# A change to a kernel

A Trainium2 kernel in raw Bass. Each change is traced through the code before it is run; then its result is given, and at the end why.

## The inputs

From the reference program:

~~~python
kernel_name = 'mk_seq_postln_d1_jaxref_r8_20e676'
_drawn_inputs = setup_inputs
def setup_inputs(seed: int=0):
    np.random.seed(seed)
    _w = jnp.asarray
    def _L0_attn_setup():
        import jax, jax.numpy as jnp
        import numpy as np
        N_HEAD = 32
        ROPE_BASE = 10000.0
        def _rope_cos_sin(T, n_elem, dtype):
            theta = 1.0 / ROPE_BASE ** (jnp.arange(0, n_elem, 2, dtype=dtype) / n_elem)
            seq_idx = jnp.arange(T, dtype=dtype)
            idx_theta = jnp.outer(seq_idx, theta)
            idx_theta2 = jnp.concatenate([idx_theta, idx_theta], axis=-1)
            return (jnp.cos(idx_theta2), jnp.sin(idx_theta2))
        def _apply_rope(x, cos, sin):
            d2 = x.shape[-1] // 2
            rot = jnp.concatenate([-x[..., d2:], x[..., :d2]], axis=-1)
            return x * cos + rot * sin
        key = jax.random.key(seed)
        k1, k2, k3, k4 = jax.random.split(key, 4)
        B, T, C = (1, 256, 512)
        s_in = 1.0 / np.sqrt(C)
        return {'x': jax.random.normal(k1, (B, T, C), jnp.float32), 'w_attn': jax.random.normal(k2, (3 * C, C), jnp.float32) * s_in, 'w_proj': jax.random.normal(k3, (C, C), jnp.float32) * s_in, 'adapter_wte': jax.random.normal(k4, (10, C), jnp.float32), 'gating': jnp.ones((1,), jnp.float32)}
    _L0_attn_in = _L0_attn_setup()
    def _L0_ffn_setup():
        import jax, jax.numpy as jnp
        import numpy as np
        TOP_K = 2
        SCALING = 32.0 / 64.0
        key = jax.random.key(seed)
        ks = jax.random.split(key, 6)
        Bsz, S, Din, Dout, R, E = (4, 256, 512, 512, 64, 16)
        x = jax.random.normal(ks[0], (Bsz, S, Din), dtype=jnp.float32)
        base_w = jax.random.normal(ks[1], (Dout, Din), dtype=jnp.float32) * 0.02
        base_b = jax.random.normal(ks[2], (Dout,), dtype=jnp.float32) * 0.02
        A = jax.random.normal(ks[3], (R, Din), dtype=jnp.float32) * (1.0 / np.sqrt(Din))
        B = jax.random.normal(ks[4], (E, Dout, R), dtype=jnp.float32) * 0.02
        router_w = jax.random.normal(ks[5], (E, Din), dtype=jnp.float32) * 0.02
        return {'x': x, 'base_w': base_w, 'base_b': base_b, 'A': A, 'B': B, 'router_w': router_w}
    _L0_ffn_in = _L0_ffn_setup()
    _d = {'L0_attn_x': _L0_attn_in['x'], 'L0_attn_w_attn': _L0_attn_in['w_attn'], 'L0_attn_w_proj': _L0_attn_in['w_proj'], 'L0_attn_adapter_wte': _L0_attn_in['adapter_wte'], 'L0_attn_gating': _L0_attn_in['gating'], 'L0_ffn_base_w': _L0_ffn_in['base_w'], 'L0_ffn_base_b': _L0_ffn_in['base_b'], 'L0_ffn_A': _L0_ffn_in['A'], 'L0_ffn_B': _L0_ffn_in['B'], 'L0_ffn_router_w': _L0_ffn_in['router_w']}
    _x0 = _d['L0_attn_x']
    _d['L0_attn_x'] = jax.random.normal(jax.random.fold_in(jax.random.key(seed), 1), (2, 1024, 512), dtype=_x0.dtype)
    del _x0
    return _d
def setup_inputs(seed=0):
    import zlib
    import numpy as np
    out = dict(_drawn_inputs(seed))
    spreads = {}
    factors = {'L0_ffn_base_b': 3.179}
    for name, (base, spread) in spreads.items():
        noise = np.random.default_rng([zlib.crc32(name.encode()), seed]).standard_normal(out[name].shape)
        drawn = base * np.exp(spread * noise) if base else spread * noise
        out[name] = jnp.asarray(drawn.astype(out[name].dtype))
    for name, factor in factors.items():
        out[name] = (out[name] * factor).astype(out[name].dtype)
    return out
~~~

## The kernel

This version passes the check below. Parts that the changes do not touch are left out, as marked.

~~~python
from contextlib import ExitStack
import concourse.bass as bass
from concourse import mybir
F32 = mybir.dt.float32
F32R = mybir.dt.float32r
I32 = mybir.dt.int32
ALU = mybir.AluOpType
ACT = mybir.ActivationFunctionType
AX = mybir.AxisListType
NB, T, C, H = 2, 1024, 512, 32
HD = C // H
J = 10
E, R = 16, 64
P = 128
CC = C // P
TT = 512
NTT = T // TT
BANK = 512
HG = 4
GB = H // HG
G = NB * GB
QT = T // P
PARTS = 2
TERMS = [(0, 0), (1, 0), (0, 1)]
KR = len(TERMS) * HD
KX = KR + 2
HALF = P // 2
NEG = -3.0e38
VW = 32
# ... lines 30 to 34 left out
MAX_BANKS = [
# ... lines 36 to 41 left out
    [(6, 0, 4)],
    [(7, 0, 4)],
# ... lines 44 to 79 stand in the diff
    return LAST_COPY_AT if g == G - 1 else COPY_AT
def norm_chunk(g):
    return LAST_NORM_CHUNK if g == G - 1 else NORM_CHUNK
SLOTS = NMX + 3
def place_slots():
    first, norm_at, calc_at, rows_at, slot, tiles = [], [], None, None, 0, 0
    for c in range(SCORE_BANKS):
        first.append(slot)
# ... lines 88 to 100 stand in the diff
def max_tile(slot):
    n = LEAD + slot - sum(a < slot for a in NORM_AT) - (ROWS_AT < slot)
    return 1 + n // NMX, n % NMX
def held(g, slot):
    if slot in NORM_AT:
        return g + NORM_OF[NORM_AT.index(slot)][0] >= 0
    return g + (1 if slot == ROWS_AT else max_tile(slot)[0]) < G
PRO = NMX + 1 + LEAD
USE0 = [PRO]
for _g in range(G):
    USE0.append(USE0[-1] + sum(held(_g, n) for n in range(SLOTS)))
MAX_TOTAL = USE0[G] + 1
def use_of(g, slot):
    return USE0[g] + sum(held(g, n) for n in range(slot))
def norm_use(g, i):
# ... lines 116 to 138 stand in the diff
CW = [("w_projT", 0), ("base_wT", 0), ("B_T", 0), ("B_T", CC)]
def runs(pick):
# ... lines 141 to 148 left out
LOADS = 2 * (len(runs(0)) + len(runs(1)))
SOFT_ORDER = [(0, 0), (1, 0), (0, 1), (2, 0), (1, 1), (3, 0), (2, 1), (3, 1)]
SOFT_STEPS = (1, 4)
SOFT_TILE = 4 * sum(SOFT_STEPS)
# ... lines 153 to 159 stand in the diff
    with eng.Fori(0, NTC // 2 - 3) as i:
# ... lines 161 to 164 left out
def build(nc, d):
    with ExitStack() as ctx:
        def sem(name):
            return ctx.enter_context(nc.semaphore(name))
        def psum(name, cols, dt=F32):
            return ctx.enter_context(nc.psum_tensor(name, [P, cols], dt))
        def sb(stack, name, shape, dt=F32):
            return stack.enter_context(nc.sbuf_tensor(name, shape, dt))
# ... lines 173 to 177 left out
        mx = [sb(ctx, f"mx{i}", [P, 2, HG, QT]) for i in range(3)]
# ... lines 179 to 181 left out
        v_all = sb(ctx, "v_all", [P, G, QT, HG * HD])
# ... lines 183 to 211 left out
        bc = ctx.enter_context(ExitStack())
# ... lines 213 to 223 left out
        qs, ks = [None] * 3, [None] * 3
        for i in range(3):
            qs[i] = sb(bc, f"qs{i}", [P, 2, T], F32R)
            ks[i] = sb(bc, f"ks{i}", [P, 2, T], F32R)
        vb = [sb(bc, f"vb{i}", [P, QT, HG, VW]) for i in range(3)]
# ... lines 229 to 235 stand in the diff
            return (flat if flat.dtype == dt else flat.bitcast(dt))[:, i * C:(i + 1) * C]
        yth, ytl = ([rows_of(qs[2], 2 * n + i).rearrange("p (c n) -> p c n", c=CC) for i in range(2)] for n in range(2))
        gth, gtl = (ks[2][:, i].rearrange("p (c n) -> p c n", c=8) for i in range(2))
# ... lines 239 to 255 left out
        with ExitStack() as b:
            pt = [sb(b, f"pt{i}", [P, HG, BANK]) for i in range(PT_BUFS)]
# ... lines 258 to 267 left out
        def half(i, dt=None):
            return bank[i // 2][:, 512 * (i % 2):512 * (i % 2) + 512]
        def max_out(use):
            if use >= USE0[G - 1]:
                return half(X_BANK if use < USE0[G] else FF_BANK[1])
            if EARLY[1] <= use <= NMX:
# ... lines 274 to 279 stand in the diff
            return not isinstance(value, int) or value > 0
# ... lines 281 to 283 left out
        def S(name):
            if name not in s:
                s[name] = sem(name)
            return s[name]
# ... lines 288 to 308 left out
        def slot_of(g):
            return 2 * g % 3
        def issue_group(eng, g, slot, done):
            for dst, src, pick in ((qs[slot], q_parts, 0), (ks[slot], k_parts, 1)):
                heads = src[g * HG:(g + 1) * HG].rearrange("(r a) s d t -> a s d r t", a=2)
                for r, n, p0 in runs(pick):
                    for par in range(2):
                        r0 = HALF * par + HD * r
# ... lines 317 to 319 left out
        def _(sp):
# ... lines 321 to 354 left out
            def load_ones(slots, done):
                sp.wait_ge(S("ones_set"), 1)
                for i in slots:
                    for par in range(2):
                        r0 = HALF * par
                        sp.dma_start(ks[i][r0 + KR:r0 + KX].rearrange("s r (q t) -> s (r q) t", t=P).bitcast(F32),
                                     ones[:].bitcast(F32)).then_inc(S(done), 16)
            def store_max(g, use):
                sp.wait_ge(S("max_read"), reads_before(use) + 1)
                for par in range(2):
                    r0 = HALF * par
# ... lines 366 to 399 left out
                sp.dma_start(wst[n], d[name].rearrange("(c p) n -> p c n", p=P)[:, k0:k0 + CC]).then_inc(S(f"cw{n}_ld"), 16)
# ... lines 401 to 410 stand in the diff
                    sp.wait_ge(S("max_read"), reads_before(MAX_TOTAL))
                    sp.dma_start(ar_raw, d["arT"].rearrange("(c p) n -> p c n", p=P)).then_inc(S("ar_ld"), 16)
# ... lines 413 to 419 stand in the diff
                    store_max(g + 1, use_of(g, ROWS_AT))
# ... lines 421 to 425 left out
            def store_out(t, m):
                sp.wait_ge(S("out_built"), t + 1)
# ... lines 428 to 434 stand in the diff
                    load_xin(j + 1, 1 - m)
# ... lines 436 to 441 left out
        def _(gp):
            gp.nop().then_inc(S("y_added"), HEAD["y_added"])
            gp.memset(ones[:].bitcast(F32), 1.0).then_inc(S("ones_set"), 1)
            gp.nop().then_inc(S("part_low"), HEAD["part_low"])
            def remainder(tau, j):
                gp.wait_ge(S("part_high"), 4 * tau + j + 1)
                gp.tensor_tensor(part[j % 2][:, 1], rope[j % 2][:], part[j % 2][:, 0], ALU.subtract).then_inc(S("part_low"), 1)
# ... lines 449 to 455 stand in the diff
                                 rden[:, q0:q0 + nq].unsqueeze(3).to_broadcast([P, nq, HG, HD]), ALU.mult).then_inc(S("y_divided"), 1)
                gp.wait_ge(S("y_divided"), k + 1)
                ydst = y_all[:, g, q0:q0 + nq].rearrange("p q n -> p (q n)")
                gp.tensor_tensor(ydst, ydst, ynew[:, q0:q0 + nq].rearrange("p q h e -> p (q h e)"),
# ... lines 460 to 466 stand in the diff
            for tau in range(TILES):
                for j in range(NU):
                    remainder(tau, j)
            gp.wait_ge(S("unit_full"), HEAD["unit_full"] + NU * TILES)
            gp.wait_ge(S("value_read"), HEAD["value_read"] + NV * (TILES - 1))
            for i in range(3):
                gp.memset(vb[i][:, :, :, HD:HD + 1], 1.0).then_inc(S("v_set"), 1)
                gp.memset(vb[i][:, :, :, HD + 1:VW], 0.0).then_inc(S("v_set"), 1)
# ... lines 475 to 501 stand in the diff
                    if HG * (st - 1) < norm_chunk(g)[1] <= HG * st and g < G - 1:
                        normalise(g, 0)
                if g == G - 1:
# ... lines 505 to 511 stand in the diff
                    gp.wait_ge(S("out_built"), t - 1)
                if isinstance(t, int) and t == 0:
                    gp.wait_ge(S("bias_ld"), 16)
                gp.tensor_tensor(xb[m], x1[m], bias[:], ALU.add).then_inc(S("x1_biased"), 1)
            def expand(t, m):
                gp.wait_ge(S("combine"), t + 1)
                gp.wait_ge(S("hidden"), t + 1)
                if ahead(t - 1):
                    gp.wait_ge(S("g_transposed"), t - 1)
                gp.tensor_tensor(gbuf[m][:], comb[m][:].unsqueeze(2).to_broadcast([P, E, R]),
                                 hr[m][:].unsqueeze(1).to_broadcast([P, E, R]), ALU.mult).then_inc(S("g_built"), 1)
# ... lines 523 to 530 left out
        def _(act):
# ... lines 532 to 615 left out
                    to_groups(11, y_out(3))
# ... lines 617 to 623 stand in the diff
            def copy_out(g, i):
# ... lines 625 to 631 stand in the diff
                bb, qt = t >> 3, t & 7
                if not isinstance(t, int):
                    bb = nc.s_assert_within(bb, 0, NB - 1, skip_runtime_bounds_check_because="t < NB * QT")
# ... lines 635 to 637 left out
            def hi_x(t, m):
                act.wait_ge(S("x1_transposed"), t + 1)
                act.copy(x_parts(t, m)[0].rearrange("p c n -> p (c n)"), x_bank(t)).then_inc(S("x1_high"), 1)
# ... lines 641 to 647 left out
            def router_exp(t, m):
                act.wait_ge(S("router_neg_max"), t + 1)
                act.copy(hr[m][:], router_bank(t)[:, 0:R]).then_inc(S("hidden"), 1)
                act.activation(ex[m][:], router_bank(t)[:, R:R + E], ACT.Exp, bias=sm[:, 8 + 2 * m:9 + 2 * m], scale=1.0,
                               accum_out=sm[:, 9 + 2 * m:10 + 2 * m]).then_inc(S("router_exp"), 1)
# ... lines 653 to 661 stand in the diff
                            copy_out(g + back, i)
                    n, k = g * SCORE_BANKS + c, NS * g + st
# ... lines 664 to 674 left out
                    if g == G - 1 and c == ROUTER_EXP_AT:
                        router_exp(0, 0)
# ... lines 677 to 686 stand in the diff
                act.copy(WEIGHTS[3][0], wst[3]).then_inc(S("b_high"), 1)
# ... lines 688 to 694 stand in the diff
                    hi_x(1, 1)
# ... lines 696 to 710 left out
                if not sure and j == 3:
                    act.wait_ge(S("y_added"), HEAD["y_added"] + len(NORM) * G)
# ... lines 713 to 716 left out
        def _(ve):
# ... lines 718 to 792 left out
            def soft_scale(tau, a_):
                m, n = 4 * tau + a_, SOFT_TILE * tau + soft_before(a_, 1)
                ve.wait_ge(S("adapter_exp"), m + 1)
                ve.tensor_reduce(asum[:, 1], asb[a_ % 2][:], AX.X, ALU.add).then_inc(S("adapter_step"), 1)
# ... lines 797 to 799 left out
                ve.tensor_scalar(asum[:, 3], asum[:, 2], gate[:, 0:1], None, ALU.mult).then_inc(S("adapter_step"), 1)
                ve.wait_ge(S("adapter_step"), n + 3)
                ve.tensor_tensor(pa[a_][:], asb[a_ % 2][:], asum[:, 3].unsqueeze(2).to_broadcast([P, H, J]),
                                 ALU.mult).then_inc(S("adapter_step"), 1)
            def max_bank(g, w, use):
                pr, par, pieces = max_of(w)
# ... lines 806 to 811 stand in the diff
                    if k0 + nk == qt + 1:
                        last = ve.tensor_tensor_reduce(blk, blk, cmask[:, BANK - nk * P:], 1.0, NEG, ALU.add, ALU.max,
                                                       mx[m][:, 0, h, qt:qt + 1])
                    else:
                        last = ve.tensor_reduce(mx[m][:, 1, h, qt:qt + 1], blk, AX.X, ALU.max)
# ... lines 817 to 822 stand in the diff
                ve.wait_ge(S("max_joined"), g + 1)
                rows = mall[:].rearrange("p (a n) -> p a n", a=2)
                ve.tensor_scalar(mneg[:, :, 0], rows, -1.0, None, ALU.mult).then_inc(S("max_neg_high"), 1)
                ve.wait_ge(S("max_neg_high"), g + 1)
                ve.scalar_tensor_tensor(out=mneg[:, :, 1], in0=rows, scalar=-1.0, in1=mneg[:, :, 0],
                                        op0=ALU.mult, op1=ALU.subtract).then_inc(S("max_negated"), 1)
            def copy_rows(g, use):
                ve.wait_ge(S("max_full"), use + 1)
                ve.tensor_copy(mrow[g % 3][:], max_out(use)[0:2 * HG * QT, 0:P]
                               ).then_inc(S("max_read"), 1)
# ... lines 833 to 868 left out
            def invert(g, i):
                q0, nq = NORM[i]
                k = len(NORM) * g + i
# ... lines 872 to 878 stand in the diff
                for slot in range(SLOTS if g < G - 1 else 0):
                    if slot == CALC_AT and g + 1 < G:
                        max_rows(g + 1, use_of(g, slot))
# ... lines 882 to 888 stand in the diff
                    else:
                        n, w = max_tile(slot)
# ... lines 891 to 896 left out
            def split(n):
                ve.wait_ge(S(f"cw{n}_ld"), 16)
                ve.tensor_copy(WEIGHTS[n][0], wst[n]).then_inc(S("cweight_high"), 1)
                ve.wait_ge(S("cweight_high"), 1)
# ... lines 901 to 910 stand in the diff
                ve.wait_ge(S("b_high"), 1)
                ve.tensor_tensor(WEIGHTS[3][1], wst[3], WEIGHTS[3][0], ALU.subtract).then_inc(S("b_low"), 1)
            def hi_y(t, m):
                ve.wait_ge(S("y_transposed"), t + 1)
                ve.tensor_copy(yth[m].rearrange("p c n -> p (c n)"), half(Y_BANK)).then_inc(S("y_high"), 1)
# ... lines 916 to 983 left out
            def route(t, m):
# ... lines 985 to 1031 left out
                ve.tensor_scalar(comb[m][:], rt[:, 5], sm[:, 68:69], 0.5, ALU.mult, ALU.mult).then_inc(S("combine"), 1)
# ... lines 1033 to 1039 left out
            ve.wait_ge(S("score_full"), (G - 1) * SCORE_BANKS)
# ... lines 1041 to 1048 left out
            invert(G - 1, 0)
            first_b_high()
# ... lines 1051 to 1057 stand in the diff
                if not sure and j == NTC + 1:
                    lo_g(j - 2)
# ... lines 1060 to 1083 left out
        def _(pe):
# ... lines 1085 to 1155 left out
            def a_trans(tau, a_, w):
                out = v_use(tau, w)
                pe.wait_ge(S("adapter_step"), SOFT_TILE * tau + soft_before(a_, 1) + SOFT_STEPS[1])
                src = pa[a_][:].rearrange("p h j -> p (h j)")
# ... lines 1160 to 1168 left out
            def free_bank(use):
                if use >= USE0[G - 1]:
                    pe.wait_ge(S("max_read"), reads_before(MAX_TOTAL))
                    pe.wait_ge(S("out_copied"), NORM_USES.index(use))
                elif use < EARLY[1]:
                    if use >= 2:
                        pe.wait_ge(S("max_read"), use - 1)
                elif use < NMX + 1:
                    n = use - EARLY[1]
                    if n >= MAX_BUFS:
                        pe.wait_ge(S("max_read"), use - MAX_BUFS + 1)
                    elif LATE_BANKS[n] < 2:
                        pe.wait_ge(S("unit_read"), HEAD["unit_read"] + 4 * (NU * TILES - 1))
                elif use <= NMX + MAX_BUFS:
# ... lines 1183 to 1194 stand in the diff
                    pe.wait_ge(S("ones0_ld"), 16 * 2)
                if g == 1 and c == 0:
                    pe.wait_ge(S("ones_ld"), 16 * 4)
# ... lines 1198 to 1210 stand in the diff
                    col += nk * P
                last.then_inc(S("max_full"), 1)
            def group_max(g, w, use):
                if w == 0:
                    pe.wait_ge(S(f"qk{g % 3}"), 16 * LOADS * (g // 3 + 1))
# ... lines 1216 to 1218 left out
            def trans_rows(g, use):
# ... lines 1220 to 1223 left out
                pe.transpose(out[0:2 * HG * QT, 0:P], mneg[:].rearrange("p a s n -> p (a s n)").bitcast(F32),
                             ident[:]).then_inc(S("max_full"), 1)
            early = [0]
            def early_max():
                w = early[0]
                if w == 0:
                    pe.wait_ge(S("qk_early"), 16 * LOADS)
# ... lines 1231 to 1297 left out
            def trans_out(g, i):
                q0, nq = NORM[i]
# ... lines 1300 to 1302 left out
                out = free_bank(norm_use(g, i))
# ... lines 1304 to 1325 stand in the diff
                for c in range(SCORE_BANKS):
                    if g == 0 and c in LEAD_CHUNKS:
# ... lines 1328 to 1330 left out
                    for slot in range(slots[c], slots[c + 1]):
# ... lines 1332 to 1336 left out
                        elif slot == ROWS_AT:
# ... lines 1338 to 1344 stand in the diff
                        back, i = NORM_OF[norm_chunk(g).index(c)]
# ... lines 1346 to 1393 left out
            def ar(t, m, parts=range(CC)):
# ... lines 1395 to 1401 left out
                if isinstance(t, int) and t == 1:
                    pe.wait_ge(S("exp_done"), G * SCORE_BANKS)
# ... lines 1404 to 1410 left out
            def first_tiles(c):
                if c == X_AT:
                    t_x(0, 0)
                if c in ROUTER_AT:
                    half_ = ROUTER_AT.index(c)
# ... lines 1416 to 1418 left out
                for t in range(2):
                    if c == Y_AT[t]:
                        t_y(t, t)
                    if c in PROJ_AT[t]:
# ... lines 1423 to 1433 stand in the diff
                if ahead(t):
                    pe.wait_ge(S("g_low"), t)
                else:
                    pe.wait_ge(S("exp_done"), G * SCORE_BANKS)
# ... lines 1438 to 1441 left out
            def base(t, m):
                if ahead(t - 1):
                    pe.wait_ge(S("ff_summed"), t - 1)
                elif isinstance(t, int) and t == 0:
                    pe.wait_ge(S("y_copied"), len(NORM) * G)
                else:
                    pe.wait_ge(S("out_copied"), len(NORM) * G)
# ... lines 1449 to 1502 left out
def kernel(L0_attn_x, L0_attn_w_attn, L0_attn_w_proj, L0_attn_adapter_wte, L0_attn_gating, L0_ffn_base_w,
# ... lines 1504 to 1509 left out
    qk = w[:2 * C].reshape(2, 2, 16, 2, 8, C).transpose(0, 1, 3, 2, 4, 5).reshape(2 * C, C)
# ... lines 1511 to 1530 left out
~~~

## The check

Each version is built for the chip and then run in the instruction-level simulator with its race detector on. The run must end, and the outputs must be finite and agree with the reference within bounds. A version can fail by a data race, a semaphore race, a deadlock, NaN or inf, wrong values, a read of memory that it has not written, or a refusal by the build. The simulator fills memory that was never written with NaN and refuses most reads of bytes that still belong to an earlier tile. The race detector takes semaphore waits and drains, with what follows from them, as order. Queue order serves between TensorE's matmuls and transposes, except in the row-tile case below; on another engine it does not order a compute instruction's write after an earlier compute instruction's read, whatever the distance. It also counts as data races, when nothing orders them, two engines on one PSUM bank and 32-partition quadrant, reads included; two matmuls from different row tiles of one tiling mode into one bank and quadrant; and two Pool instructions in which different Q7 cores both read or both write the same 16 partitions, the cores being counted from each operand's start partition. A wait on an engine's compute instruction covers its earlier compute instructions. Most reads of SBUF or PSUM bytes last written under another tensor's name are refused, padding included.

## Change 1, to the kernel above

~~~diff
--- before.py
+++ after.py
@@ -44,36 +44,68 @@
     [(7, 4, 4)],
 ]
 NMB = len(MAX_BANKS)
+JOINED, EXCESS = 7, 8
+BANK_ORDER = [[2, 6, 0, 1, 4, EXCESS, 3, 5, JOINED], [0, EXCESS, 5, 3, 1, 2, JOINED, 6, 4]]
+EXCESS_FROM = 4
+EXCESS_LAG = 1
+EXCESS_AT = [3, 5, 10, 16]
+NEGATE_STEP = 5
 NMX = HG * NMB
 LEAD = 8
 ROWS_LAG = 2
 NORM_LAG = 3
 NORM = [(0, 4), (4, 4)]
-STEPS = [(0, 0), (0, 3), (0, 1), (0, 2)] + [(1, kb) for kb in (0, 7, 1, 6, 2, 5, 3, 4)]
-NS = len(STEPS)
-LAST_STEP = [max(n for n in range(NS) if STEPS[n][0] == hf) for hf in range(2)]
+def width(hf, kb):
+    return min(BANK, (hf + 1) * BANK - kb * P)
+def whole(hf, kb):
+    return [[(h, hf, kb, 0)] for h in range(HG)]
+def joint(hf, kb, kb2):
+    return [[(h, hf, kb, 0), (h, hf, kb2, width(hf, kb))] for h in range(HG)]
+def halves(*blocks):
+    return [[(h, hf, kb, 0), (h + 2, hf, kb, width(hf, kb))] for hf, kb in blocks for h in range(2)]
+TILE_STEPS = [whole(0, 0), halves((0, 2), (1, 6)), joint(0, 1, 3), whole(1, 0), joint(1, 5, 7), whole(1, 1),
+              whole(1, 4), whole(1, 2), whole(1, 3)]
+NS = len(TILE_STEPS)
 SCORE_BANKS = HG * NS
 SCORE_BUFS, MAX_BUFS, PT_BUFS = 3, 4, 6
-DIAGONAL = [n for n in range(NS) if STEPS[n][1] // 4 == STEPS[n][0]]
-def queries(st):
-    hf, kb = STEPS[st]
-    return max(hf * BANK, kb * P), (hf + 1) * BANK
-def width(st):
-    return queries(st)[1] - queries(st)[0]
+PLACE = {(hf, kb, h): (st, i, col) for st, chunks in enumerate(TILE_STEPS) for i, pieces in enumerate(chunks)
+         for h, hf, kb, col in pieces}
+assert all(sum(width(hf, kb) for _, hf, kb, _ in pieces) == BANK for chunks in TILE_STEPS for pieces in chunks)
+VALUE_STEPS = [(0, [0]), (0, [2]), (0, [1, 3]), (1, [0]), (1, [6]), (1, [5, 7]), (1, [1]), (1, [4]), (1, [2]), (1, [3])]
+NPV = len(VALUE_STEPS)
+LAST_VALUE = [max(i for i, (hf, _) in enumerate(VALUE_STEPS) if hf == half_) for half_ in range(2)]
+def tile_of(i):
+    hf, kbs = VALUE_STEPS[i]
+    return PLACE[hf, kbs[0], 0][0]
+def chunks_of(i):
+    hf, kbs = VALUE_STEPS[i]
+    return sorted({PLACE[hf, kb, h][1] for kb in kbs for h in range(HG)})
+def last_chunk(i):
+    return HG * tile_of(i) + chunks_of(i)[-1]
+READ_UP = [1 + max(i for i in range(NPV) if tile_of(i) == st) for st in range(NS)]
+LAST_OF_PT = [max(st for st in range(NS) if (NS * (G - 1) + st) % PT_BUFS == i) for i in range(PT_BUFS)]
+MASKED = sorted((i for i, (hf, kbs) in enumerate(VALUE_STEPS) if any(kb // 4 == hf for kb in kbs)), key=last_chunk)
 def max_of(w):
     pr, r = divmod(w, 2 * NMB)
-    return pr, r % 2, MAX_BANKS[r // 2]
-VALUES_AT = [13, 17, 19, 22, 26, 33, 37, 42, 44, 48, 51, 57]
-COPY_AT = [23, 58]
-PAIRS_AT = [0, 2, 6, 7, 11, 13, 16, 18, 22, 23, 26, 28, 31, 33, 37, 41, 42, 46]
-NORM_CHUNK = [30, 35]
+    return pr, 1 - r % 2, MAX_BANKS[BANK_ORDER[pr][r // 2]]
+def bank_of(w):
+    pr, r = divmod(w, 2 * NMB)
+    return BANK_ORDER[pr][r // 2]
+def excess(g, w):
+    return g >= EXCESS_FROM and bank_of(w) == EXCESS
+def joined(g, w):
+    return g >= EXCESS_FROM and bank_of(w) == JOINED
+VALUES_AT = [9, 12, 17, 20, 22, 27, 30, 34, 38, 42]
+COPY_AT = [18, 43]
+MAX_AT = [1, 2, 2, 4, 5, 6, 6, 7, 9, 9, 9, 11, 11, 11, 12, 14, 14, 16, 17, 17, 17, 19, 20, 22, 22, 23, 25, 26, 26, 27, 31, 31, 31, 33, 33, 35]
+NORM_CHUNK = [15, 31]
 NORM_OF = [(-1, 1), (0, 0)]
-assert all(a < b for a, b in zip(VALUES_AT, VALUES_AT[1:])) and VALUES_AT[-1] - SCORE_BANKS < VALUES_AT[0]
-assert COPY_AT[0] + SCORE_BUFS <= VALUES_AT[LAST_STEP[0] + 1]
-assert COPY_AT[1] - SCORE_BANKS + SCORE_BUFS <= VALUES_AT[0] and COPY_AT[0] < SCORE_BANKS <= COPY_AT[1]
-LAST_VALUES_AT = [15, 21, 27, 31, 36, 39, 41, 42, 45, 48, 49, 50]
-LAST_COPY_AT = [32, 58]
-LAST_NORM_CHUNK = [13, 39]
+assert all(a <= b for a, b in zip(VALUES_AT, VALUES_AT[1:])) and VALUES_AT[-1] - SCORE_BANKS < VALUES_AT[0]
+assert COPY_AT[0] < VALUES_AT[LAST_VALUE[0] + 1]
+assert COPY_AT[1] - SCORE_BANKS < VALUES_AT[0] and COPY_AT[0] < SCORE_BANKS <= COPY_AT[1]
+LAST_VALUES_AT = [11, 14, 20, 23, 27, 29, 31, 33, 36, 37]
+LAST_COPY_AT = [24, 44]
+LAST_NORM_CHUNK = [10, 29]
 def values_at(g):
     return LAST_VALUES_AT if g == G - 1 else VALUES_AT
 def copy_at(g):
@@ -88,13 +120,13 @@
         if c in NORM_CHUNK:
             norm_at.append(slot)
             slot += 1
-        for _ in range(PAIRS_AT.count(c)):
+        for _ in range(MAX_AT.count(c)):
             if tiles == NMX - LEAD:
                 calc_at = slot
             if tiles == NMX - LEAD + ROWS_LAG:
                 rows_at = slot
                 slot += 1
-            slot, tiles = slot + 2, tiles + 2
+            slot, tiles = slot + 1, tiles + 1
     assert slot == SLOTS and tiles == NMX
     return first + [SLOTS], norm_at, calc_at, rows_at
 FIRST, NORM_AT, CALC_AT, ROWS_AT = place_slots()
@@ -116,23 +148,37 @@
     if i == 0:
         return use_of(g, NORM_AT[1])
     return use_of(g + 1, NORM_AT[0]) if g + 1 < G else USE0[G]
+def slots_with(kind, g):
+    return [n for n in range(SLOTS) if n != ROWS_AT and n not in NORM_AT and held(g, n) and kind(g + max_tile(n)[0], max_tile(n)[1])]
+EXCESS_USES = [use_of(_g, n) for _g in range(G) for n in slots_with(excess, _g)]
+EXCESS_CHUNK = {n: EXCESS_LAG + max(c for c in range(SCORE_BANKS) if FIRST[c] <= n) for n in slots_with(excess, EXCESS_FROM)}
+assert len(EXCESS_CHUNK) == HG and all(max_tile(n)[0] == 1 for n in EXCESS_CHUNK)
 NORM_USES = [norm_use(_g, i) for _g in range(G) for i in range(len(NORM))]
 def reads_before(use):
-    return use - sum(n < use for n in NORM_USES)
+    return use - sum(n < use for n in NORM_USES) - sum(n < use for n in EXCESS_USES)
+def excess_before(g):
+    return sum(len(slots_with(excess, n)) for n in range(min(g, G)))
+def joins_read(g):
+    return reads_before(use_of(g, slots_with(joined, g)[-1])) + 1
+def head_of(w):
+    pr, par, _ = max_of(w)
+    return 2 * par + pr
+EXCESS_HEADS = [head_of(max_tile(n)[1]) for n in slots_with(excess, EXCESS_FROM)]
 NTC = NB * QT
 EARLY = (14, 20)
 EARLY_AT = [[(1, 1), (1, 3), (2, 1), (2, 2), (3, 0), (3, 1), (3, 3)], [(1, 1), (1, 2), (1, 3)]]
 LATE_ROTATE = (22, 26)
 LATE_BANKS = [6, 7, 0, 1]
-KEEP_CHUNKS = [3, 5, 8, 11]
-KEEP_PAIRS = [23, 28]
+KEEP_CHUNKS = [2, 4, 6, 8]
+KEEP_MAXIMA = [17, 22]
 LEAD_FIRST = 3
 LEAD_CHUNKS = [2]
-Y_AT = [0, 7]
-PROJ_AT = [(6, 12, 19, 20), (25, 29, 33, 35)]
-X_AT, ROUTER_AT, Y2_AT = 34, (40, 42), 44
-HIGH_X_AT, ROUTER_EXP_AT, TILE_Y_AT, HIGH_Y_AT = 34, 47, 38, 45
-SPLIT_GROUP = G - 4
+Y_AT = [0, 5]
+PROJ_AT = [(4, 9, 14, 15), (19, 22, 25, 26)]
+X_AT, ROUTER_AT, Y2_AT = 26, (30, 32), 33
+HIGH_X_AT, ROUTER_EXP_AT, TILE_Y_AT, HIGH_Y_AT = 26, 35, 29, 34
+SPLIT_GROUPS = [7, 9, 11, 13]
+SPLIT_STEP = 7
 Y_BANK, PROJ_BANK, X_BANK, ROUTER_BANK, FF_BANK = 3, 4, 5, 2, (7, 6)
 LAST_EXPANDED = 6
 WARM_UP = 6
@@ -153,7 +199,7 @@
 def soft_before(a_, part_):
     return sum(SOFT_STEPS[p_] for _, p_ in SOFT_ORDER[:SOFT_ORDER.index((a_, part_))])
 def first_slots(c):
-    return min(FIRST[c], max(0, 2 * ((c - LEAD_CHUNKS[-1] - 2) // 2)))
+    return min(FIRST[c], max(0, 4 * (c - LEAD_CHUNKS[-1] - 2) // 3))
 def drive_tiles(eng, step):
     for j in range(4):
         step(j, j % 2)
@@ -229,7 +275,8 @@
         yts = sb(bc, "yts", [P, T])
         rden = sb(bc, "rden", [P, QT, HG])
         ynew = sb(bc, "ynew", [P, QT, HG, HD])
-        yrow = [sb(bc, f"yrow{i}", [P, BANK]) for i in range(len(NORM))]
+        yrow = [sb(bc, f"yrow{i}", [P, 4, HG, HD + 1]) for i in range(len(NORM))]
+        nq = sb(bc, "nq", [P, 2, P], F32R)
         def rows_of(buf, i, dt=F32R):
             dims = "p a t" if len(buf.shape) == 3 else "p a b c"
             flat = buf[:].rearrange(f"{dims} -> p ({dims[2:]})")
@@ -274,6 +321,8 @@
                 return half(LATE_BANKS[(use - EARLY[1]) % MAX_BUFS])
             return half(6 + use % 2) if use < EARLY[1] else half(SCORE_BUFS + use % MAX_BUFS)
         values_out = half(SCORE_BUFS + MAX_BUFS)
+        def excess_buf(g, h):
+            return v_all[:, g + 1 - HG + h].rearrange("p q n -> p (q n)")
         block = ctx.enter_context(nc.Block())
         s = {}
         def ahead(value):
@@ -401,10 +450,11 @@
             def sp_group(g):
                 if g + 2 < G:
                     load_group(g + 2)
-                if g == SPLIT_GROUP - 1:
-                    sp.wait_ge(S("v_built"), GB)
+                if g == SPLIT_GROUPS[0]:
+                    sp.wait_ge(S("max_read"), joins_read(6))
                     load_weight(0)
                 if g == G - 2:
+                    sp.wait_ge(S("max_read"), joins_read(10))
                     load_weight(1)
                     sp.dma_start(rev[:], d["rev"]).then_inc(S("rev_ld"), 16)
                 if g == G - 1:
@@ -413,7 +463,7 @@
                     sp.wait_ge(S("v_built"), G)
                     for n in (2, 3):
                         load_weight(n)
-                    sp.wait_ge(S("pv_done"), (G - 1) * NS)
+                    sp.wait_ge(S("pv_done"), (G - 1) * NPV)
                     load_xin(0, 0)
                     load_xin(1, 1)
                 if g + 1 < G:
@@ -428,7 +478,7 @@
                 sp.dma_start(o_d[bass.ds(t * P, P), :], outb[m][:]).then_inc(S(f"ost{m}"), 16)
             for g in range(G):
                 sp_group(g)
-            sp.wait_ge(S("pv_done"), NS * G)
+            sp.wait_ge(S("pv_done"), NPV * G)
             sp.dma_start(bias[:], d["base_b"].partition_broadcast(P)).then_inc(S("bias_ld"), 16)
             def sp_c(j, m):
                 if not isinstance(j, int) or 1 <= j < NTC - 1:
@@ -449,7 +499,7 @@
             def normalise(g, i):
                 q0, nq = NORM[i]
                 k = len(NORM) * g + i
-                src = yrow[i][:, 0:nq * P].rearrange("p (q h e) -> p q h e", q=nq, h=HG)
+                src = yrow[i]
                 gp.wait_ge(S("den_inverted"), k + 1)
                 gp.wait_ge(S("y_added"), HEAD["y_added"] + k)
                 gp.tensor_tensor(ynew[:, q0:q0 + nq], src[:, :, :, 0:HD],
@@ -460,7 +510,7 @@
                                  ALU.add).then_inc(S("y_added"), 1)
             def build_v(g):
                 if g >= 3:
-                    gp.wait_ge(S("pv_done"), NS * (g - 2))
+                    gp.wait_ge(S("pv_done"), NPV * (g - 2))
                 gp.wait_ge(S("v_set"), 6)
                 gp.tensor_copy(vb[g % 3][:, :, :, 0:HD], v_all[:, g].rearrange("p q (h e) -> p q h e", e=HD)
                                ).then_inc(S("v_built"), 1)
@@ -475,27 +525,55 @@
             build_v(0)
             gp.wait_ge(S("part_low"), HEAD["part_low"] + 4 * TILES)
             def tile_y(t):
-                gp.wait_ge(S("pv_done"), (G - 2) * NS)
+                gp.wait_ge(S("pv_done"), (G - 2) * NPV)
                 gp.wait_ge(S("y_added"), HEAD["y_added"] + len(NORM) * GB)
                 gp.tensor_copy(ytile[t].rearrange("p (g n) -> p g n", g=GB), y_all[:, 0:GB, t, :]).then_inc(S("y_tile"), 1)
+            def negate_q(g):
+                gp.wait_ge(S(f"qk{(g + 1) % 3}"), 16 * LOADS * ((g + 1) // 3 + 1))
+                gp.wait_ge(S("excess_copied"), excess_before(g))
+                gp.wait_ge(S("diag_masked"), len(MASKED) * (g - 1) + sum(tile_of(i) < NEGATE_STEP for i in MASKED))
+                for par in range(2):
+                    r0 = HALF * par
+                    gp.tensor_scalar(nq[r0:r0 + KR], qs[slot_of(g + 1)][r0:r0 + KR, :, T - P:].bitcast(F32), -1.0, None, ALU.mult
+                                     ).then_inc(S("q_negated"), 1)
+                    gp.wait_ge(S("q_negated"), 2 * (g + 1 - EXCESS_FROM) + par + 1)
+            def mask_excess(g, i):
+                blk = excess_buf(g, EXCESS_HEADS[i])[:, BANK - P:]
+                gp.wait_ge(S("excess_copied"), excess_before(g) + i + 1)
+                gp.affine_select(out=blk, in_=blk, compare_op=ALU.is_ge, fill=0.0, base=0,
+                                 pattern=[[-1, P]], channel_multiplier=1).then_inc(S("excess_masked"), 1)
             def split_proj(c_):
                 gp.wait_ge(S("cw0_ld"), 16)
                 gp.tensor_copy(wph[:, c_], wst[0][:, c_]).then_inc(S("wp_high"), 1)
                 gp.wait_ge(S("wp_high"), c_ + 1)
                 gp.tensor_tensor(wpl[:, c_], wst[0][:, c_], wph[:, c_], ALU.subtract).then_inc(S("wp_low"), 1)
+            def mask_diagonal(g, i):
+                hf, kbs = VALUE_STEPS[i]
+                chunks = chunks_of(i)
+                buf = pt[(NS * g + tile_of(i)) % PT_BUFS][:, chunks[0]:chunks[-1] + 1]
+                gp.wait_ge(S("exp_done"), g * SCORE_BANKS + last_chunk(i) + 1)
+                cols = sorted({PLACE[hf, kb, h][2] for kb in kbs for h in range(HG)})
+                for col in cols:
+                    blk = buf[:, :, col:col + P]
+                    last = gp.affine_select(out=blk, in_=blk, compare_op=ALU.is_ge, fill=0.0, base=0,
+                                            pattern=[[0, len(chunks)], [1, P]], channel_multiplier=-1)
+                last.then_inc(S("diag_masked"), 1)
             def gp_group(g):
                 if g == G - 2:
                     tile_y(0)
                     tile_y(1)
                 for st in range(NS):
-                    if g == SPLIT_GROUP and 1 <= st <= CC:
-                        split_proj(st - 1)
-                    if st in DIAGONAL:
-                        gp.wait_ge(S("exp_done"), g * SCORE_BANKS + HG * (st + 1))
-                        blk = pt[(NS * g + st) % PT_BUFS][:, :, 0:P]
-                        gp.affine_select(out=blk, in_=blk, compare_op=ALU.is_ge, fill=0.0, base=0,
-                                         pattern=[[0, HG], [1, P]], channel_multiplier=-1).then_inc(S("diag_masked"), 1)
-                    if st == LAST_STEP[0] and g + 1 < G:
+                    if g in SPLIT_GROUPS and st == SPLIT_STEP:
+                        split_proj(SPLIT_GROUPS.index(g))
+                    for i in range(len(slots_with(excess, g))):
+                        if EXCESS_AT[i] // HG == st:
+                            mask_excess(g, i)
+                    if st == NEGATE_STEP and g + 1 < G and slots_with(excess, g + 1):
+                        negate_q(g + 1)
+                    for i in MASKED:
+                        if tile_of(i) == st:
+                            mask_diagonal(g, i)
+                    if st == tile_of(LAST_VALUE[0]) and g + 1 < G:
                         build_v(g + 1)
                     if HG * (st - 1) < norm_chunk(g)[0] <= HG * st and g > 0:
                         normalise(g - 1, 1)
@@ -505,7 +583,7 @@
                     normalise(g, 0)
             for g in range(G):
                 gp_group(g)
-            gp.wait_ge(S("pv_done"), NS * G)
+            gp.wait_ge(S("pv_done"), NPV * G)
             def add_bias(t, m):
                 gp.wait_ge(S("x1_built"), t + 1)
                 if ahead(t - 1):
@@ -617,7 +695,7 @@
             act.wait_ge(S("part_high"), 4 * TILES)
             act.wait_ge(S("value_full"), NV * TILES)
             def evac_y(g, i):
-                act.wait_ge(S("pv_done"), NS * g + LAST_STEP[i] + 1)
+                act.wait_ge(S("pv_done"), NPV * g + LAST_VALUE[i] + 1)
                 if g > 0:
                     act.wait_ge(S("max_full"), norm_use(g - 1, i) + 1)
                 act.copy(yts[:, i * BANK:(i + 1) * BANK], values_out).then_inc(S("y_copied"), 1)
@@ -625,7 +703,8 @@
                 act.wait_ge(S("max_full"), norm_use(g, i) + 1)
                 if g > 0:
                     act.wait_ge(S("y_divided"), len(NORM) * (g - 1) + i + 1)
-                act.copy(yrow[i][:], max_out(norm_use(g, i))).then_inc(S("out_copied"), 1)
+                act.copy(yrow[i][:].rearrange("p q h e -> p (q h) e"),
+                         max_out(norm_use(g, i)).rearrange("p (q e) -> p q e", e=VW)[:, :, 0:HD + 1]).then_inc(S("out_copied"), 1)
             def tile_y(t, m):
                 if ahead(t - 1):
                     act.wait_ge(S("y_transposed"), t - 1)
@@ -653,9 +732,20 @@
             def hi_y(t, m):
                 act.wait_ge(S("y_transposed"), t + 1)
                 act.copy(yth[m].rearrange("p c n -> p (c n)"), half(Y_BANK)).then_inc(S("y_high"), 1)
+            def copy_excess(g, i):
+                use = use_of(g, slots_with(excess, g)[i])
+                if i == 0:
+                    act.wait_ge(S("v_built"), g + 1)
+                    if slots_with(joined, g - 1):
+                        act.wait_ge(S("max_read"), joins_read(g - 1))
+                act.wait_ge(S("max_full"), use + 1)
+                act.activation(excess_buf(g, EXCESS_HEADS[i]), max_out(use), ACT.Relu).then_inc(S("excess_copied"), 1)
             def act_group(g):
                 for c in range(SCORE_BANKS):
                     st, h = divmod(c, HG)
+                    for i, slot in enumerate(slots_with(excess, g)):
+                        if EXCESS_CHUNK[slot] == c:
+                            copy_excess(g, i)
                     if c in norm_chunk(g):
                         back, i = NORM_OF[norm_chunk(g).index(c)]
                         if g + back >= 0:
@@ -677,10 +767,10 @@
                     if g == G - 1 and c == HIGH_Y_AT:
                         hi_y(2, 0)
                     if h == 0 and k >= PT_BUFS:
-                        act.wait_ge(S("pv_done"), k - PT_BUFS + 1)
+                        act.wait_ge(S("pv_done"), NPV * ((k - PT_BUFS) // NS) + READ_UP[(k - PT_BUFS) % NS])
                     act.wait_ge(S("score_full"), n + 1)
-                    act.activation(pt[k % PT_BUFS][:, h, 0:width(st)], half(n % SCORE_BUFS)[:, 0:width(st)],
-                                   ACT.Exp, scale=float(HD) ** -0.5).then_inc(S("exp_done"), 1)
+                    act.activation(pt[k % PT_BUFS][:, h], half(n % SCORE_BUFS), ACT.Exp,
+                                   scale=float(HD) ** -0.5).then_inc(S("exp_done"), 1)
             def high_b():
                 act.wait_ge(S("cw3_ld"), 16)
                 act.wait_ge(S("score_full"), G * SCORE_BANKS)
@@ -688,7 +778,7 @@
             for g in range(G):
                 act_group(g)
             evac_y(G - 1, 1)
-            act.wait_ge(S("pv_done"), NS * G)
+            act.wait_ge(S("pv_done"), NPV * G)
             def act_c(j, m):
                 sure = not isinstance(j, int)
                 if not sure and j == 1:
@@ -806,6 +896,12 @@
                 h = 2 * par + pr
                 ve.wait_ge(S("max_full"), use + 1)
                 src, m = max_out(use), g % 3
+                if joined(g, w):
+                    i = EXCESS_HEADS.index(h)
+                    ve.wait_ge(S("excess_masked"), excess_before(g - 1) + i + 1)
+                    ve.tensor_tensor_reduce(src, src, excess_buf(g - 1, h), 1.0, NEG, ALU.add, ALU.max,
+                                            mx[m][:, 1, h, QT - 1:QT]).then_inc(S("max_read"), 1)
+                    return
                 col, last = 0, None
                 for qt, k0, nk in pieces:
                     blk = src[:, col:col + nk * P]
@@ -817,6 +913,8 @@
                     col += nk * P
                 last.then_inc(S("max_read"), 1)
             def max_rows(g, use):
+                if EXCESS_FROM <= g:
+                    ve.wait_ge(S("slot_cleared"), min(g + 1 - EXCESS_FROM, 3))
                 ve.wait_ge(S("max_read"), reads_before(use))
                 ve.tensor_reduce(mall[:], mx[g % 3][:].rearrange("p s h q -> p (h q) s"), AX.X, ALU.max
                                  ).then_inc(S("max_joined"), 1)
@@ -872,7 +970,7 @@
                 ve.wait_ge(S("out_copied"), k + 1)
                 if g > 0:
                     ve.wait_ge(S("y_divided"), k - len(NORM) + 1)
-                src = yrow[i][:, 0:nq * P].rearrange("p (q h e) -> p q h e", q=nq, h=HG)
+                src = yrow[i]
                 ve.reciprocal(rden[:, q0:q0 + nq], src[:, :, :, HD:HD + 1].rearrange("p q h e -> p q (h e)")
                               ).then_inc(S("den_inverted"), 1)
             def ve_group(g):
@@ -882,7 +980,10 @@
                     if slot - NORM_LAG in NORM_AT and held(g, slot - NORM_LAG):
                         back, i = NORM_OF[NORM_AT.index(slot - NORM_LAG)]
                         invert(g + back, i)
-                    if slot in NORM_AT or not held(g, slot):
+                    if slot == SLOTS - 1 and EXCESS_FROM - 3 <= g < EXCESS_FROM:
+                        ve.wait_ge(S("max_joined"), g + 1)
+                        ve.memset(mx[g % 3][:, 0, :, QT - 1], NEG).then_inc(S("slot_cleared"), 1)
+                    if slot in NORM_AT or not held(g, slot) or slot in slots_with(excess, g):
                         continue
                     if slot == ROWS_AT:
                         copy_rows(g + 1, use_of(g, slot))
@@ -901,10 +1002,10 @@
                 ve.tensor_tensor(WEIGHTS[n][1], wst[n], WEIGHTS[n][0], ALU.subtract).then_inc(S("cweight_low"), 1)
             def first_b_high():
                 ve.wait_ge(S("cw2_ld"), 16)
-                ve.wait_ge(S("pv_done"), (G - 1) * NS + 7)
+                ve.wait_ge(S("pv_done"), (G - 1) * NPV + READ_UP[LAST_OF_PT[0]])
                 ve.tensor_copy(WEIGHTS[2][0], wst[2]).then_inc(S("first_b_high"), 1)
             def first_b_low():
-                ve.wait_ge(S("pv_done"), (G - 1) * NS + 8)
+                ve.wait_ge(S("pv_done"), (G - 1) * NPV + READ_UP[LAST_OF_PT[1]])
                 ve.wait_ge(S("first_b_high"), 1)
                 ve.tensor_tensor(WEIGHTS[2][1], wst[2], WEIGHTS[2][0], ALU.subtract).then_inc(S("b_low"), 1)
             def low_b():
@@ -1051,7 +1152,7 @@
             first_b_low()
             lo_y(2, 0)
             route(0, 0)
-            ve.wait_ge(S("pv_done"), G * NS)
+            ve.wait_ge(S("pv_done"), G * NPV)
             ve.wait_ge(S("rev_ld"), 16)
             def ve_c(j, m):
                 sure = not isinstance(j, int)
@@ -1183,12 +1284,13 @@
                     pe.wait_ge(S("max_read"), NMX - 1 if (use % MAX_BUFS) != 3 else NMX + 1)
                 elif use - MAX_BUFS in NORM_USES:
                     pe.wait_ge(S("out_copied"), NORM_USES.index(use - MAX_BUFS) + 1)
+                elif use - MAX_BUFS in EXCESS_USES:
+                    pe.wait_ge(S("excess_copied"), EXCESS_USES.index(use - MAX_BUFS) + 1)
                 else:
                     pe.wait_ge(S("max_read"), reads_before(use - MAX_BUFS) + 1)
                 return max_out(use)
             def score(g, c):
-                st, h = divmod(c, HG)
-                (_, kb), (q0, q1) = STEPS[st], queries(st)
+                st, i = divmod(c, HG)
                 if c == 0:
                     pe.wait_ge(S(f"mrow{g % 3}"), 32 * (g // 3 + 1))
                 if g == 0 and c == 0:
@@ -1198,13 +1300,21 @@
                 n = g * SCORE_BANKS + c
                 if n >= SCORE_BUFS:
                     pe.wait_ge(S("exp_done"), n + 1 - SCORE_BUFS)
-                r0 = HALF * (h % 2)
-                pe.matmul(half(n % SCORE_BUFS)[:, 0:q1 - q0], ks[slot_of(g)][r0:r0 + KX, h // 2, kb * P:(kb + 1) * P],
-                          qs[slot_of(g)][r0:r0 + KX, h // 2, q0:q1], start=True, stop=True).then_inc(S("score_full"), 1)
+                for h, hf, kb, col in TILE_STEPS[st][i]:
+                    r0, n_ = HALF * (h % 2), width(hf, kb)
+                    last = pe.matmul(half(n % SCORE_BUFS)[:, col:col + n_], ks[slot_of(g)][r0:r0 + KX, h // 2, kb * P:(kb + 1) * P],
+                                     qs[slot_of(g)][r0:r0 + KX, h // 2, (hf + 1) * BANK - n_:(hf + 1) * BANK], start=True, stop=True)
+                last.then_inc(S("score_full"), 1)
             def max_scores(g, w, use, slot):
                 pr, par, pieces = max_of(w)
                 r0 = HALF * par
                 out, col = free_bank(use), 0
+                if excess(g, w):
+                    pe.wait_ge(S("q_negated"), 2 * (g + 1 - EXCESS_FROM))
+                    pe.matmul(out, qs[slot][r0:r0 + KR, pr, T - P:], ks[slot][r0:r0 + KR, pr, BANK:], start=True, stop=False)
+                    pe.matmul(out, nq[r0:r0 + KR, pr], ks[slot][r0:r0 + KR, pr, 0:BANK], start=False, stop=True
+                              ).then_inc(S("max_full"), 1)
+                    return
                 for qt, k0, nk in pieces:
                     last = pe.matmul(out[:, col:col + nk * P], qs[slot][r0:r0 + KR, pr, qt * P:(qt + 1) * P],
                                      ks[slot][r0:r0 + KR, pr, k0 * P:(k0 + nk) * P], start=True, stop=True)
@@ -1304,22 +1414,25 @@
                 for q in range(nq):
                     last = pe.transpose(out[:, q * P:(q + 1) * P], yts[:, (q0 + q) * P:(q0 + q + 1) * P], ident[:])
                 last.then_inc(S("max_full"), 1)
-            def weighted(g, st):
-                (hf, kb), (q0, q1) = STEPS[st], queries(st)
-                if st == 0:
+            def weighted(g, i):
+                hf, kbs = VALUE_STEPS[i]
+                if i == 0:
                     pe.wait_ge(S("v_built"), g + 1)
-                if st == 0 and g > 0:
+                if i == 0 and g > 0:
                     pe.wait_ge(S("y_copied"), 2 * g)
-                if st == LAST_STEP[0] + 1:
+                if i == LAST_VALUE[0] + 1:
                     pe.wait_ge(S("y_copied"), 2 * g + 1)
-                if st in DIAGONAL:
-                    pe.wait_ge(S("diag_masked"), 8 * g + DIAGONAL.index(st) + 1)
+                if i in MASKED:
+                    pe.wait_ge(S("diag_masked"), len(MASKED) * g + MASKED.index(i) + 1)
                 else:
-                    pe.wait_ge(S("exp_done"), g * SCORE_BANKS + HG * (st + 1))
-                src = pt[(NS * g + st) % PT_BUFS]
-                for h in range(HG):
-                    last = pe.matmul(values_out[VW * h:VW * h + VW, q0 - hf * BANK:], vb[g % 3][:, kb, h, :],
-                                     src[:, h, 0:q1 - q0], start=(kb == 0), stop=(st == LAST_STEP[hf]))
+                    pe.wait_ge(S("exp_done"), g * SCORE_BANKS + last_chunk(i) + 1)
+                for kb in kbs:
+                    for h in range(HG):
+                        st, n, col = PLACE[hf, kb, h]
+                        n_ = width(hf, kb)
+                        last = pe.matmul(values_out[VW * h:VW * h + VW, BANK - n_:], vb[g % 3][:, kb, h, :],
+                                         pt[(NS * g + st) % PT_BUFS][:, n, col:col + n_],
+                                         start=(kb == 0), stop=(i == LAST_VALUE[hf] and kb == kbs[-1]))
                 last.then_inc(S("pv_done"), 1)
             def pe_group(g):
                 slots = FIRST if g else [first_slots(c) for c in range(SCORE_BANKS)] + [SLOTS]
@@ -1338,7 +1451,7 @@
                             trans_rows(g + 1, use_of(g, slot))
                         else:
                             n, w = max_tile(slot)
-                            if g == 0 and c in KEEP_PAIRS and slot == slots[c]:
+                            if g == 0 and c in KEEP_MAXIMA and slot == slots[c]:
                                 keep_on(free_bank(use_of(g, slot)), 2 * P)
                             group_max(g + n, w, use_of(g, slot))
                     if g == G - 1 and c in norm_chunk(g):
@@ -1423,11 +1536,11 @@
                         proj(t, t, [PROJ_AT[t].index(c)])
             for g in range(G):
                 pe_group(g)
-            for st in range(NS):
-                if st == NS - 1:
+            for i in range(NPV):
+                if i == NPV - 1:
                     t_x(1, 1)
-                if values_at(G - 1)[st] >= SCORE_BANKS:
-                    weighted(G - 1, st)
+                if values_at(G - 1)[i] >= SCORE_BANKS:
+                    weighted(G - 1, i)
             proj(2, 0)
             def t_g(t, m):
                 pe.wait_ge(S("g_built"), t + 1)
~~~

### Trace

1. Hunks in order.
   - Tables: nine bank-wide score tiles (`TILE_STEPS`), ten value steps, new chunk tables, `BANK_ORDER`, excess/joined banks.
   - Use counting: `EXCESS_USES`, `reads_before`, `joins_read`. Then last-group positions, `SPLIT_GROUPS` and `first_slots`.
   - Buffers: `yrow` becomes [P,4,4,17], `nq` is new, `excess_buf` lies in `v_all`.
   - SP: weight loads wait on `max_read`, and `pv_done` counts use NPV.
   - Pool: `negate_q`, `mask_excess`, `mask_diagonal`.
   - Act: `copy_excess`, full-bank exp, compact `copy_out`.
   - Vector: joined reduction, `slot_cleared` memset, `READ_UP` waits.
   - PE: multi-piece scores, accumulated excess, `weighted` over `PLACE`.

2. Tile geometry. width(0,2)=width(1,6)=256. (0,1)/(0,3) are 384/128, and (1,5)/(1,7) likewise. Every chunk fills 512 columns, so the exp of `half(n % SCORE_BUFS)` reads only written columns. The query start is (hf+1)*512-n_: for (1,5) it is 640 = 5*128, correct.

3. Do two pieces of one bank come from different row tiles? `joint` keeps one head. `halves` pairs h with h+2, and r0 is `HALF * (h % 2)`, so both share a row tile. There is no conflict.

4. Masks. Value steps sit in tiles 0,1,2,3,1,4,5,6,7,8. MASKED sorted by last chunk (3,5,7,11,19,27) is [0,1,4,2,5,7], which is also Pool's issue order. For i=2 the cols are 0 and 384, both diagonal blocks. For i=4 the slice is chunks 2:4, cols 0 and 256. PE waits 6g+index+1; i=4 waits 6g+3. The counts match.

5. pt reuse. READ_UP=[1,5,3,4,6,7,8,9,10]. Tile 1 is held until value step 4 at chunk 22, and its buffer is next wanted by tile 7 at chunk 28. Tile 8 is read by i=9 at chunk 42, which is chunk 6 of the next group; its buffer is wanted at chunk 20. In the last group (135+st)%6 gives pt0 last tile 3 and pt1 last tile 4, so the B weight copies wait for +4 and +6. Both are right.

6. Accumulation. hf 0 starts at i=0 (kb 0, full width) and hf 1 at i=3 (kb 0, full width). Each head writes its own 32-partition quadrant. By the Trainium skill's PSUM page `first_mm` clears only bank × written quadrants, so one head's start leaves the others alone.

7. Excess arithmetic. The bank gets q·k[512:] - q·k[:512]; Relu, then zero where key > query in the last block; adding the low-half scores gives max(low, high). The matmul pair uses start=True, then start=False, on one row tile. Relu writes SBUF from PSUM, which is legal. The joined reduction has one PSUM and one SBUF tensor input, also legal.

8. Schedule of the excess. Its w values are 10,11,20,21, so tiles 2,3,12,13 at chunks 2,4,11,11, copied at 3,5,12,12. The heads are 2,0,3,1. Joined w 16,17,30,31 have heads 2,0,3,1 at chunks 9,9,20,22. Masks run at Pool steps 0,1,2,4. Pool step 2 waits for the copy at chunk 12, while value step 2 needs that Pool step only at chunk 17, so no cycle forms. `free_bank` waits on the matching `excess_copied` count, and `reads_before` drops those uses, matching the slots Vector skips.

9. Is `excess_buf` free? Group g uses `v_all[g-3..g]`. Act waits `v_built` g+1, so Pool's reads of 0..g are done, and `joins_read(g-1)` covers Vector's reads of the three shared slices. Group 3 has no earlier joins. Slices 0..3 end with group 6, and 0..7 with group 10; the loads of weights 0 and 1 wait for exactly those. The last loads follow `reads_before(MAX_TOTAL)`. The definition of `wst` is left out; the counts fit four slices each.

10. `nq`. In gp_group(2), `negate_q(3)` reads group 4 after `qk1` reaches 2*16*LOADS. q_negated goes to 2, and PE waits 2*(4+1-4)=2. The overwrite waits `excess_copied` through the current group, which follows the PE reads. It writes partitions 0..47 and 64..111, and PE reads only those. Later reloads of the q slot follow PE work that itself waited on `q_negated`; the reload's exact wait is left out.

11. Pool cores: the par 1 instruction starts at partition 64. The preceding `y_added` instruction starts at 0 and has no wait of its own, but the wait on par 0's `q_negated` comes before par 1 and covers earlier Pool instructions. The wait after par 1 protects what follows. The check counts it as a data race when nothing orders two Pool instructions in which different Q7 cores both read or both write the same 16 partitions.

12. `slot_cleared`: groups 1,2,3 clear mx[1], mx[2], mx[0] after `max_joined`; users are groups 4,5,6. Leading tiles for 4 begin in group 2. `max_rows` waits 1,2,3. The other half of the column gets the joined maximum, so no NaN or stale value enters.

13. Last group: `weighted(3)` is at chunk 23 and waits y_copied 2g+1, yet the copy stands at Act chunk 24. Is that a deadlock? Act's evacuation call is among left-out lines; the printed tail of its loop has exp last, so the copy presumably precedes exp 24 and needs only score 23. PE must have issued score(23) before `weighted` in that chunk; that order is also left out. With score first it closes; the assert covers only the ordinary table. Other groups have 18 < 20, and 7 < 9.

14. Last-group tiles: x at 26, normalisation at 29, router at 30 and 32, y at 33 keep the old order 34, 39, 40 and 42, 44. Bank waits there are semaphores, mostly in left-out lines. `tile_y` and `copy_out` now share Act chunk 29; nothing printed makes one need the other.

15. `yrow` views: [P,16,17] from [P,16,32][:,:,0:17]; denominator at index 16. `yrow` saves 1920 B and `nq` costs 1024 B, so space shrinks. Local names `nq` shadow the tensor only in functions that do not use it.

16. Weighing: no certain fault is found. The riskiest new access is the Relu copy into `v_all`, closed by `v_built` and `joins_read`. The remaining doubt is the chunk 23/24 ordering of step 13. The forecast is a pass.

Verdict before the run: it passes the check (chance of passing: 77 in 100).

### Result

The version passed the check.

## Why change 1 passed

A near version deadlocked:

~~~text
DeadlockException: Deadlock detected!
simulate(): machine quiescent with 41 timeline(s) still parked — deadlock:
  core 0 I-1564: parked on SemWait { wait: SyncWait { sync_type: semaphore, id: 156, ant_name: Some("y_divided"), wait_mode: sem_ge_imm, wait_value: Some(1), wait_reg: None }, receive_overhead_ns: 8 }
  core 0 I-236: parked on SemWait { wait: SyncWait { sync_type: semaphore, id: 132, ant_name: Some("score_full"), wait_mode: sem_ge_imm, wait_value: Some(72), wait_reg: None }, receive_overhead_ns: 0 }
[cut]
~~~

From that version to this one:

~~~diff
--- before.py
+++ after.py
@@ -99,5 +99,5 @@
 COPY_AT = [18, 43]
 MAX_AT = [1, 2, 2, 4, 5, 6, 6, 7, 9, 9, 9, 11, 11, 11, 12, 14, 14, 16, 17, 17, 17, 19, 20, 22, 22, 23, 25, 26, 26, 27, 31, 31, 31, 33, 33, 35]
-NORM_CHUNK = [15, 33]
+NORM_CHUNK = [15, 31]
 NORM_OF = [(-1, 1), (0, 0)]
 assert all(a <= b for a, b in zip(VALUES_AT, VALUES_AT[1:])) and VALUES_AT[-1] - SCORE_BANKS < VALUES_AT[0]
@@ -200,5 +200,5 @@
     return sum(SOFT_STEPS[p_] for _, p_ in SOFT_ORDER[:SOFT_ORDER.index((a_, part_))])
 def first_slots(c):
-    return min(FIRST[c], max(0, 2 * ((c - LEAD_CHUNKS[-1] - 2) // 2)))
+    return min(FIRST[c], max(0, 4 * (c - LEAD_CHUNKS[-1] - 2) // 3))
 def drive_tiles(eng, step):
     for j in range(4):
~~~

The easiest break is `gp_group`'s call of `normalise(g, 0)`. In every group but the last it runs only when `HG * (st - 1) < norm_chunk(g)[1] <= HG * st` for some `st` in `range(NS)`. NS fell from 12 to 9, so `st` ends at 8 and the largest position served is 32. `NORM_CHUNK = [15, 31]` gives 28 < 31 <= 32, so the call is made at `st` 8. The old 35 was safe with NS 12, through `st` 9.

The near version's 33 needs `st` 9, which never comes. Pool therefore never issues `normalise(0, 0)`. In group 1 at `st` 4 it reaches `normalise(0, 1)`, which waits for `y_added` to reach HEAD plus 1, and no instruction supplies that. The first `y_divided` increment is never made, matching the parked wait for 1; likely it belongs to group 1's `copy_out` or `invert`, since the message names no engine. Pool's later masks are missing too: value step 7, at chunk 34, needs the mask of tile 6. The wait for `score_full` 72, group 1's chunk 35, is likely a consequence.

The deciding rule is in the code: a wait needs an increment that is actually issued. The `first_slots` edit does not alter this condition; the two edits were not run separately.

On a chip. No chip run of this version is shown, and a pass in the simulator leaves that open.

The trace in hindsight. The forecast was right. The table, masking, buffer-reuse and excess counts in steps 4, 5, 8, 9, 10 and 12 recompute to the values given. The trace nevertheless never tested Pool's `normalise` condition against the shorter `range(NS)`, the one place where the near version broke. Its closest step, 13, examined Act's copy position and rested partly on left-out lines ("the copy presumably precedes exp 24"); step 14 also relied on bank waits mostly in left-out lines. The passing run settles step 13's doubt about chunks 23 and 24 for the simulator.

To carry over. When a change shortens a loop whose body fires work by a window test on a position table, check that every table entry still falls in some trip's window: here the second `NORM_CHUNK` entry must be at most `HG * (NS - 1)` = 32.
